# A change to a kernel

A Trainium2 kernel in Tile. Each change is traced through the code before it is run; then its result is given, and at the end why.

## The inputs

From the reference program:

~~~python
kernel_name = 'mk_conv_attn_hybrid_d4_conv_nhwc256_0fd46f'
~~~

The reference program's inputs, by name, type and shape:

~~~text
x: float32 [4, 32, 32, 256]
L0_conv_ln1_g: float32 [256]
L0_conv_ln1_b: float32 [256]
L0_conv_w_in: float32 [256, 512]
L0_conv_b_in: float32 [512]
L0_conv_conv_w: float32 [3, 3, 1, 512]
L0_conv_conv_b: float32 [512]
L0_conv_w_x: float32 [512, 144]
L0_conv_w_dt: float32 [16, 512]
L0_conv_dt_bias: float32 [512]
L0_conv_A_log: float32 [512, 64]
L0_conv_D_skip: float32 [512]
L0_conv_ln2_g: float32 [512]
L0_conv_ln2_b: float32 [512]
L0_conv_w_out: float32 [512, 256]
L0_conv_b_out: float32 [256]
L1_conv_w1: float32 [1, 1, 256, 128]
L1_conv_b1: float32 [128]
L1_conv_g1: float32 [128]
L1_conv_be1: float32 [128]
L1_conv_m1: float32 [128]
L1_conv_v1: float32 [128]
L1_conv_w2: float32 [3, 3, 4, 128]
L1_conv_b2: float32 [128]
L1_conv_g2: float32 [128]
L1_conv_be2: float32 [128]
L1_conv_m2: float32 [128]
L1_conv_v2: float32 [128]
L1_conv_w3: float32 [1, 1, 128, 256]
L1_conv_b3: float32 [256]
L2_attn_edge_index: int32 [2, 69632]
L2_attn_Wq: float32 [256, 256]
L2_attn_bq: float32 [256]
L2_attn_Wk: float32 [256, 256]
L2_attn_bk: float32 [256]
L2_attn_Wv: float32 [256, 256]
L2_attn_bv: float32 [256]
L2_attn_Wo: float32 [256, 256]
L2_attn_bo: float32 [256]
L2_attn_gamma: float32 [256]
L2_attn_beta: float32 [256]
L2_ffn_router_w: float32 [8, 256]
L2_ffn_w1: float32 [8, 256, 256]
L2_ffn_b1: float32 [8, 256]
L2_ffn_w2: float32 [8, 256, 256]
L2_ffn_b2: float32 [8, 256]
L3_attn_W_in: float32 [256, 1024]
L3_attn_b_in: float32 [1024]
L3_attn_W_conv: float32 [512, 512]
L3_attn_b_conv: float32 [512]
L3_attn_A_log: float32 [512, 16]
L3_attn_W_bc: float32 [512, 32]
L3_attn_b_bc: float32 [32]
L3_attn_W_dt: float32 [512, 512]
L3_attn_b_dt: float32 [512]
L3_attn_W_out: float32 [512, 256]
L3_attn_b_out: float32 [256]
L3_ffn_gate_w: float32 [256, 8]
L3_ffn_gate_b: float32 [8]
L3_ffn_W1: float32 [8, 256, 512]
L3_ffn_b1: float32 [8, 512]
L3_ffn_W2: float32 [8, 512, 256]
L3_ffn_b2: float32 [8, 256]
~~~

## The kernel

This version passes the check below. Parts that the changes do not touch are left out, as marked.

~~~python
from contextlib import ExitStack
import concourse.bass as bass
import concourse.tile as tile
from concourse import mybir
from concourse.masks import make_block_diagonal, make_identity
F32 = mybir.dt.float32
BF16 = mybir.dt.bfloat16
I32 = mybir.dt.int32
AF = mybir.ActivationFunctionType
ALU = mybir.AluOpType
AX = mybir.AxisListType
PSUM = bass.MemoryType.PSUM
DRAM = bass.MemoryType.DRAM
P = 128
NB = 4
L = 1024
TB = L // P
C = 256
DI = 512
DC = DI // P
HEADS, HD = 8, 32
NEXP = 8
NEG = -1.0e30
SCATTERS = ((0, 64), (64, 96), (96, 160), (160, 288), (288, 544))
SCANS = ((0, 0), (0, 1), (3, 0), (0, 2), (3, 1), (0, 3), (3, 2), (3, 3))
STAGES = (
    ("front", 0, None), ("front", 1, None), ("front", 2, None), ("front", 3, None), ("middle", 0, (0, 0)),
    ("middle", 1, (0, 1)), ("middle", 2, (0, 2)), ("middle", 3, (0, 3)), ("last", 0, (3, 0)),
    ("last", 1, (3, 1)), ("last", 2, (3, 2)),
)
SAFE = 40.0
SORTS = 2
AHEAD = 12
LATEST = 5
OWN, EARLY = 9.6, 10
LEAD, LAG, TICKS = 0.0, 4.0, 2
VEC_PACKS = (
    (
        ("L0_conv_ln1_g", 2), ("L0_conv_ln1_b", 2), ("L0_conv_b_in", 4), ("L0_conv_conv_w", 36),
        ("L0_conv_conv_b", 4), ("L0_conv_dt_bias", 4), ("L0_conv_D_skip", 4), ("L0_conv_ln2_g", 4),
        ("L0_conv_ln2_b", 4), ("L1_conv_b1", 1), ("L1_conv_g1", 1), ("L1_conv_be1", 1),
        ("L1_conv_m1", 1), ("L1_conv_v1", 1), ("L1_conv_b2", 1), ("L1_conv_g2", 1),
        ("L1_conv_be2", 1), ("L1_conv_m2", 1), ("L1_conv_v2", 1), ("L2_attn_bq", 2),
        ("L2_attn_bk", 2), ("L2_attn_bv", 2), ("L3_attn_b_in", 8), ("L3_attn_b_conv", 4), ("L3_attn_b_dt", 4),
    ),
    (("L2_ffn_b1", 16), ("L3_ffn_b1", 32)),
)
def columns(x):
    n = 1
    for k in x.shape[1:]:
        n *= k
    return n
def matmul_us(out, lhsT=None, rhs=None, **_):
    if lhsT is None:
        lhsT = out
    us = 0.46e-3 * columns(out)
    if lhsT.dtype != BF16:
        us = max(4 * us, 0.3)
    if out.shape[0] <= 32:
        return us / 4
    return us / 2 if lhsT.shape[0] <= 32 else us
def by_columns(per, fixed, of=0):
    def us(*args, **kw):
        x = args[of] if len(args) > of else next(iter(kw.values()))
        return fixed + per * 1e-3 * columns(x)
    return us
class Metered:
    COST = {
        "tensor": {"matmul": matmul_us, "transpose": lambda out, *_: 0.3},
        "vector": {
            "tensor_tensor": by_columns(1.18, 0.06), "scalar_tensor_tensor": by_columns(1.5, 0.06),
            "tensor_scalar": by_columns(1.0, 0.06), "tensor_copy": by_columns(1.0, 0.06),
            "tensor_tensor_scan": by_columns(2.23, 0.0), "tensor_reduce": by_columns(1.0, 0.1, 1),
            "reciprocal": by_columns(6.5, 0.1), "bn_stats": by_columns(1.3, 0.06, 1),
            "bn_aggr": lambda *_: 0.18,
        },
        "scalar": {"activation": by_columns(0.95, 0.18), "copy": by_columns(0.95, 0.18)},
        "gpsimd": {
            "tensor_tensor": by_columns(2.3, 0.06), "memset": by_columns(1.0, 0.1),
            "indirect_dma_start": lambda **_: 1.0,
        },
    }
    def __init__(self, what, clock, name=None):
        self.what, self.clock, self.name = what, clock, name
    def __getattr__(self, key):
        got = getattr(self.what, key)
        if self.name is None:
            return Metered(got, self.clock, key) if key in self.COST else got
        cost = self.COST[self.name].get(key)
        if cost is None:
            return got
        def run(*args, **kw):
            self.clock[self.name] += cost(*args, **kw)
            return got(*args, **kw)
        return run
class Hybrid:
    def __init__(self, ctx, tc, a, out):
        self.ctx, self.tc, self.nc, self.a = ctx, tc, tc.nc, a
        self.out = out.rearrange("b h w c -> (b h w) c")
        nc = self.nc
        self.const = const = ctx.enter_context(tc.tile_pool(name="const", bufs=1))
        self.dram = ctx.enter_context(tc.tile_pool(name="dram", bufs=1, space=DRAM))
        self.ident = const.tile([P, P], F32, name="ident")
        make_identity(nc, self.ident)
        self.identb = const.tile([P, P], BF16, name="identb")
        nc.vector.tensor_copy(self.identb, self.ident)
        order = const.tile([P, NEXP], I32, name="order")
        nc.gpsimd.iota(order, pattern=[[-1, NEXP]], base=NEXP, channel_multiplier=0)
        self.order = const.tile([P, NEXP], F32, name="orderf")
        nc.vector.tensor_copy(self.order, order)
        self.eps = {}
        for e in (1e-5, 1e-3):
            self.eps[e] = const.tile([P, 1], F32, name=f"eps{len(self.eps)}")
            nc.vector.memset(self.eps[e], e)
        self.x0 = const.tile([P, TB, C], F32, name="x0")
        nc.sync.dma_start(self.x0, self.image(a["x"].rearrange("b h w c -> (b h w) c"), 0))
        self.w_in0 = self.weight(const, "L0_conv_w_in", 2)
        self.mem = {}
# ... lines 119 to 123 left out
    def side_psum(self, pool):
        self.psum, self.turn = pool, 0
    def ps(self, name, shape=(P, 512), dtype=F32):
        self.turn += 1
        tag, bufs = (("s", 2), ("s", 2), ("acc", 1))[self.turn % 3]
        return self.psum.tile(list(shape), dtype, tag=tag, name=name, bufs=bufs)
    def pipe(self, items, *steps, cost=1.0, cut=False):
        items = list(items)
# ... lines 132 to 138 left out
    def load_vectors(self):
        nc, a = self.nc, self.a
        self.vec = {}
        with self.tc.tile_pool(name="vstage", bufs=1) as sp, self.tc.tile_pool(
            name="vpsum", bufs=1, space=PSUM
        ) as pp:
            for n, pack in enumerate(VEC_PACKS):
                rows = sum(k for _, k in pack)
                stage = sp.tile([rows, P], F32, name=f"vstage{n}")
# ... lines 148 to 158 left out
                ps = pp.tile([P, rows], F32, name=f"vps{n}")
                nc.tensor.transpose(ps, stage, self.ident[:rows, :rows])
                cols = self.const.tile([P, rows], F32, name=f"cols{n}")
# ... lines 162 to 166 left out
    def rows(self, name):
# ... lines 168 to 170 left out
    def weight(self, pool, name, chunks, src=None):
        src = self.a[name] if src is None else src
        w = pool.tile([P, chunks, src.shape[-1]], F32, name="w_" + name)
        self.nc.sync.dma_start(w, src.rearrange("(k p) n -> p k n", p=P))
        return w
    def rstd(self, pool, var, eps, n, tag):
# ... lines 177 to 182 left out
        nc.scalar.activation(r, r, AF.Exp, scale=-0.5)
        w = pool.tile([P, n], F32, tag=tag + "_w", name=tag + "_w")
        nc.vector.tensor_tensor(w, r, r, ALU.mult)
        nc.vector.tensor_tensor(w, w, v, ALU.mult)
        nc.vector.tensor_scalar(w, w, -0.5, 1.5, ALU.mult, ALU.add)
        nc.vector.tensor_tensor(r, r, w, ALU.mult)
# ... lines 189 to 191 left out
    def norm(self, pool, src, n, out, tag):
# ... lines 193 to 196 left out
            nc.vector.bn_stats(st, src[:, j, :])
            nc.vector.bn_aggr(mv[:, j, :], st)
        yield from self.pipe(range(n), stats, cost=0.8)
        r = self.rstd(pool, mv[:, :, 1], 1e-5, n, tag)
        yield 0.8
        b = pool.tile([P, n], F32, tag=tag + "_b", name=tag + "_b")
        nc.vector.scalar_tensor_tensor(b, mv[:, :, 0], -1.0, r, ALU.mult, ALU.mult)
        yield 0.5
        for j in range(n):
            nc.scalar.activation(
                out[:, j, :], src[:, j, :], AF.Identity, bias=b[:, j : j + 1], scale=r[:, j : j + 1]
            )
            if j % 4 == 3:
                yield 0.7
    def turned(self, src, n, dst, gain=None):
        nc = self.nc
        def one(item):
            c, g = item
            ps = self.ps("ps_tr")
            for k in range(4):
                nc.tensor.transpose(
                    ps[:, k * P : (k + 1) * P], src[:, 4 * g + k, c * P : (c + 1) * P], self.ident
                )
            to = dst[:, c, g * 512 : (g + 1) * 512]
            if gain is None:
                nc.scalar.copy(to, ps)
            else:
                nc.scalar.activation(
                    to, ps, AF.Identity, bias=gain[1][:, c : c + 1], scale=gain[0][:, c : c + 1]
                )
        yield from self.pipe([(c, g) for c in range(2) for g in range(n // 4)], one, cost=0.8)
    def add_rows(self, dst, row, n):
        for j in range(0, n, 2):
            self.nc.gpsimd.tensor_tensor(
                dst[:, j : j + 2, :], dst[:, j : j + 2, :],
                row.unsqueeze(1).to_broadcast([P, 2, C]), ALU.add,
            )
            yield 0.6
    def mm(self, ps, w, src, chunks, cols):
        for k in range(chunks):
            self.nc.tensor.matmul(
                ps, lhsT=w(k), rhs=src[:, k, cols], start=(k == 0), stop=(k == chunks - 1)
            )
    def scan_setup(self, stage, psum, name, n):
        nc, pool = self.nc, self.const
        G = P // n
        units = DI // G
        cols = pool.tile([P, units], F32, name="A_" + name)
        flat = self.a[name].rearrange("(u g) n -> u (g n)", g=G)
        for k in range(0, units, P):
            m = min(P, units - k)
            raw = stage.tile([m, P], F32, name=f"Ar{k}_" + name)
            nc.sync.dma_start(raw, flat[k : k + m, :])
            ps = psum.tile([P, P], F32, tag="pre", name="ps_A")
            nc.tensor.transpose(ps[:, :m], raw, self.ident[:m, :m])
            nc.scalar.activation(cols[:, k : k + m], ps[:, :m], AF.Exp)
        nc.vector.tensor_scalar(cols, cols, -1.0, None, ALU.mult)
        spread = pool.tile([3 * 32, 32 // G, P], BF16, name="spread_" + name)
        for s in range(3):
            rows = slice(32 * s, 32 * s + 32)
            nc.vector.tensor_copy(
                spread[rows].rearrange("p i (g n) -> p (i g) n", n=n),
                self.ident[rows, rows].unsqueeze(2).to_broadcast([32, 32, n]),
            )
        mine = stage.tile([P, G], F32, name="mine_" + name)
        nc.vector.tensor_reduce(
            mine, self.ident.rearrange("p (g n) -> p g n", n=n), AX.X, ALU.add
        )
        collect = pool.tile([P, 32 // G, 32], F32, name="collect_" + name)
        nc.gpsimd.memset(collect, 0.0)
        for i in range(32 // G):
            nc.vector.tensor_copy(collect[:, i, G * i : G * i + G], mine)
        return cols, spread, collect
    def scans(self, mp, psum):
        nc = self.nc
        units = []
        for scan in SCANS:
            G = P // self.states[scan[0]]
            units += [
                (scan, d, c, i, j)
# ... lines 277 to 283 stand in the diff
            if k >= len(units):
                return
            scan, d, c, i, j = units[k]
            if (c, i, j) != (0, 0, 0):
                return
            n = self.states[scan[0]]
            self.need(scan, d)
            if d == 0:
                bct = self.mem["bc", *scan]
                pair = []
                for t in range(2):
                    x = mp.tile([P, L], F32, tag=f"rows{t}", name=f"rows{t}", bufs=2)
                    for g in range(P // n):
                        nc.sync.dma_start(x[g * n : (g + 1) * n, :], bct[t * n : (t + 1) * n, :])
                    pair.append(x)
                rows[scan] = pair
            S = mp.tile([3 * 32, 4, L], BF16, tag="S", name="S", bufs=2)
            for s in range(3):
                nc.sync.dma_start(
                    S[32 * s : 32 * s + 32, :, :],
                    self.mem["parts", *scan, d][s].rearrange("(j p) t -> p j t", p=32),
                )
            chunks[scan, d] = S
        def chunks_ahead(k):
            if k + AHEAD < len(units) and units[k + AHEAD][2:] == (0, 0, 0):
                waiting.append(k + AHEAD)
            while waiting:
                scan, d = units[waiting[0]][:2]
                if waiting[0] - k > LATEST and ("parts", *scan, d) not in self.ready:
                    break
                chunk(waiting.pop(0))
        def spread(k, what, to):
            scan, d, c, i, j = units[k]
            n = self.states[scan[0]]
            G = P // n
            for g in range(G):
                r = 64 * c + 32 * j + G * i + g
                nc.sync.dma_start(
                    to[g * n : (g + 1) * n, :],
                    self.mem[what, *scan, d][r : r + 1, :].to_broadcast([n, L]),
                )
        def load(k):
            if k >= len(units) or k in own:
                return
# ... lines 328 to 344 stand in the diff
        def make(k):
            if k + EARLY - 3 in own:
                scan, d, c, i, j = units[k + EARLY - 3]
                G = P // self.states[scan[0]]
                a, h = own[k + EARLY - 3]
                col = (d * P + 64 * c + 32 * j) // G + i
                nc.scalar.activation(a, a, AF.Exp, scale=self.tables[scan[0]][0][:, col : col + 1])
                self.real.gpsimd.tensor_tensor(h, h, rows[scan][0], ALU.mult)
            if k + EARLY - 5 in own:
                a, h = own[k + EARLY - 5]
                self.real.gpsimd.tensor_tensor_scan(h, a, h, 0.0, ALU.mult, ALU.add)
            if k + EARLY - 8 in own:
                a, h = own[k + EARLY - 8]
                self.real.gpsimd.tensor_tensor(h, h, rows[units[k + EARLY - 8][0]][1], ALU.mult)
                state[k + EARLY - 8] = h
        def decay(k):
            if k >= len(units) or k in own:
                return
            scan, d, c, i, j = units[k]
            G = P // self.states[scan[0]]
            col = (d * P + 64 * c + 32 * j) // G + i
            nc.scalar.activation(
                state[k], state[k], AF.Exp, scale=self.tables[scan[0]][0][:, col : col + 1]
            )
        def first(k):
            if k >= len(units) or k in own:
                return
            scan, d, c, i, j = units[k]
            spread = self.tables[scan[0]][1]
            G = P // self.states[scan[0]]
            ps = psum.tile([P, L], F32, tag="x", name="ps_rep", bufs=2)
            for g in range(2):
                cols = slice(g * 512, (g + 1) * 512)
                nc.tensor.matmul(
                    ps[:, cols], lhsT=spread[:, i, :], rhs=chunks[scan, d][:, 2 * c + j, cols],
                    start=True, stop=True,
                )
            state[k] = (state[k], ps)
        def pair(k):
            nonlocal y
            scan, d, c, i, j = units[k]
            n = self.states[scan[0]]
            per = 32 * n // P
            collect = self.tables[scan[0]][2]
            if i == 0:
                y = psum.tile([P, 512], F32, tag="y", name="ps_y", bufs=1)
            h = [state.pop(k - 1), state.pop(k)]
            for g in range(2):
                for j in range(2):
                    at = 32 * (2 * g + j)
                    nc.tensor.matmul(
                        y[at : at + 32, :], lhsT=collect[:, i, :],
                        rhs=h[j][:, g * 512 : (g + 1) * 512],
                        start=(i == 0), stop=(i == per - 1), tile_position=(0, at),
                    )
            if i == per - 1:
                yo = mp.tile([P, 512], F32, tag="yo", name="yo", bufs=2)
                nc.scalar.copy(yo, y)
                to = self.keep(("y", *scan, d, c), [64, L])
                for g in range(2):
                    nc.sync.dma_start(to[:, g * 512 : (g + 1) * 512], yo[64 * g : 64 * g + 64, :])
                if d == DC - 1 and c == 1:
                    self.done.add(scan)
        for k in range(AHEAD):
            chunk(k)
        for k in range(4):
            load(k)
        decay(0)
        decay(1)
        first(0)
        for k in range(len(units) + 6):
            chunks_ahead(k)
            choose(k + EARLY)
            load(k + 4)
            first(k + 1)
            decay(k + 2)
            make(k)
            if k < len(units) and k not in own:
                a, inp = state.pop(k)
                B, Cm = rows[units[k][0]]
                nc.vector.tensor_tensor(inp, inp, B, ALU.mult)
            yield
            if k < len(units) and k not in own:
                h = mp.tile([P, L], F32, tag="h", name="h", bufs=7)
                nc.vector.tensor_tensor_scan(h, a, inp, 0.0, ALU.mult, ALU.add)
                nc.gpsimd.tensor_tensor(h, h, Cm, ALU.mult)
                state[k] = h
            if k % 2 == 1 and 4 <= k < len(units) + 4:
                pair(k - 4)
            yield
    def need(self, scan, d):
        late = False
        while ("parts", *scan, d) not in self.ready:
            if self.advance() is None:
                raise RuntimeError(f"{scan} waits for a stage that waits for it")
            late = True
            for _ in range(0 if self.sorted else SORTS):
                next(self.mask_work, None)
        if late:
            self.clock.update(dict.fromkeys(self.clock, max(self.clock.values())))
    def advance(self):
        if self.stage is None:
            can = [x for x in self.todo if x[2] is None or x[2] in self.done]
            if not can:
                return None
            self.todo.remove(can[0])
            self.stage = getattr(self, can[0][0])(can[0][1])
        cost = next(self.stage, None)
        if cost is None:
            self.stage = None
            return 0.0
        return cost
    def run(self):
        self.done, self.ready = set(), set()
        self.todo, self.stage = list(STAGES), None
        nc, tc = self.nc, self.tc
        with tc.tile_pool(name="scan", bufs=1) as mp, tc.tile_pool(
            name="scps", bufs=1, space=PSUM
        ) as psum, tc.tile_pool(name="sdps", bufs=1, space=PSUM) as side, tc.manual_schedule():
            self.side_psum(side)
# ... lines 465 to 474 stand in the diff
                    if max(clock.values()) > clock["vector"] + LEAD or self.advance() is None:
                        break
            while self.advance() is not None:
                pass
            self.nc = nc
        assert not self.todo
        with tc.tile_pool(name="lps", bufs=2, space=PSUM) as pp:
            self.side_psum(pp)
            for _ in self.last(NB - 1):
                pass
    def steps(self, fp, key, w, src, chunks, bias, u):
        nc = self.nc
        for d in range(DC):
            self.keep(("dt", *key, d), [P, L])
            self.keep(("dtu", *key, d), [P, L])
            self.keep(("parts", *key, d), [3, P, L], BF16)
        got = {}
        def tile2(tag, bufs):
            return fp.tile([P, 512], F32, tag="sp_" + tag, name="sp_" + tag, bufs=bufs)
        def project(item):
            d, g = item
            got[item] = ps = self.ps("ps_dt")
            self.mm(ps, lambda k: w(k, d), src, chunks, slice(g * 512, (g + 1) * 512))
            r, e, l = (tile2(t, n) for t, n in (("r", 3), ("e", 2), ("l", 3)))
            nc.scalar.activation(r, ps, AF.Relu, bias=bias[:, d : d + 1])
            nc.scalar.activation(e, ps, AF.Abs, bias=bias[:, d : d + 1])
            self.log_table()
            nc.scalar.activation(e, e, AF.Exp, scale=-1.0)
            nc.scalar.activation(ps, e, AF.Identity, bias=1.0)
            nc.scalar.activation(l, ps, AF.Ln)
            got[item] = r, e, ps, l
        def add(item):
            d, g = item
            r, e, one, l = got[item]
            nc.vector.scalar_tensor_tensor(e, one, -1.0, e, ALU.add, ALU.subtract)
            nc.gpsimd.tensor_tensor(l, l, e, ALU.subtract)
            nc.gpsimd.tensor_tensor(r, l, r, ALU.add)
            nc.gpsimd.tensor_tensor(l, r, u[:, d, g * 512 : (g + 1) * 512], ALU.mult)
        def split(item):
            d, g = item
            r, _, _, x = got[item]
            nc.sync.dma_start(self.mem["dt", *key, d][:, g * 512 : (g + 1) * 512], r)
            nc.sync.dma_start(self.mem["dtu", *key, d][:, g * 512 : (g + 1) * 512], x)
            X = fp.tile([P, 3, 512], BF16, tag="parts", name="parts", bufs=3)
            rest = tile2("x", 2)
            nc.scalar.copy(X[:, 0, :], x)
            nc.vector.tensor_tensor(rest, x, X[:, 0, :], ALU.subtract)
            nc.scalar.copy(X[:, 1, :], rest)
            got[item] = rest, X
        def low(item):
            rest, X = got[item]
            nc.gpsimd.tensor_tensor(X[:, 2, :], rest, X[:, 1, :], ALU.subtract)
        def store(item):
            d, g = item
            _, X = got.pop(item)
            nc.sync.dma_start(
                self.mem["parts", *key, d][:, :, g * 512 : (g + 1) * 512].rearrange("s p t -> p s t"), X
            )
            if g == 1:
                self.ready.add(("parts", *key, d))
        yield from self.pipe(
            [(d, g) for d in range(DC) for g in range(2)], project, add, split, low, store, cost=3.0
        )
    def prepare0(self, st, psum):
        nc, vec = self.nc, self.vec
        w_out = self.weight(st, "L0_conv_w_out", DC)
        self.bout0 = self.rows("L0_conv_b_out")
        ps = psum.tile([P, C], F32, tag="pre", name="ps_b")
        for d in range(DC):
            nc.tensor.matmul(
                ps,
                lhsT=vec["L0_conv_ln2_b"][:, d : d + 1].to_broadcast([P, P]),
                rhs=w_out[:, d, :],
                start=(d == 0),
                stop=(d == DC - 1),
            )
        nc.vector.tensor_tensor(self.bout0, self.bout0, ps, ALU.add)
        for d in range(DC):
            nc.vector.tensor_scalar(
                w_out[:, d, :], w_out[:, d, :], vec["L0_conv_ln2_g"][:, d : d + 1], None, ALU.mult
# ... lines 555 to 557 left out
        ps = psum.tile([P, C], F32, tag="pre", name="ps_m")
# ... lines 559 to 566 left out
    def front(self, b):
# ... lines 568 to 570 left out
        with tc.tile_pool(name=f"f{b}", bufs=1, side="right") as op:
# ... lines 572 to 575 left out
            with tc.tile_pool(name=f"fa{b}", bufs=1, side="right") as fp:
                if b == 0:
                    x = self.x0
                else:
                    x = fp.tile([P, TB, C], F32, name="x0")
# ... lines 581 to 592 left out
                def inward(item):
                    d, g, k = item
                    pad = pads[d % 2]
                    if g < 0:
# ... lines 597 to 611 left out
                        for k in range(5 * h, 5 + 4 * h):
                            col = k * DC + d
                            nc.scalar.activation(
                                diag[:, k, :], self.ident, AF.Copy,
                                scale=vec["L0_conv_conv_w"][:, col : col + 1],
# ... lines 617 to 642 left out
            with tc.tile_pool(name=f"fb{b}", bufs=1, side="right") as fp:
# ... lines 644 to 669 left out
    def back0(self, b, tb):
        nc, tc, vec = self.nc, self.tc, self.vec
        with tc.tile_pool(name=f"k{b}", bufs=1, side="right") as sp:
# ... lines 673 to 682 left out
            for d in range(DC):
                nc.vector.scalar_tensor_tensor(
                    y[:, d, :], u[:, d, :], vec["L0_conv_D_skip"][:, d : d + 1], y[:, d, :],
                    ALU.mult, ALU.add,
# ... lines 687 to 710 left out
            def add(j):
                nc.vector.scalar_tensor_tensor(
                    tb[:, j, :], got.pop(j)[:, :C], r[:, j : j + 1], tb[:, j, :], ALU.mult, ALU.add
                )
            yield from self.pipe(range(TB), project, add, cost=1.7)
    def prepare1(self, st, psum):
        nc, vec = self.nc, self.vec
        G, CG = 32, 4
        self.b3 = self.rows("L1_conv_b3")
# ... lines 720 to 723 left out
        rep = st.tile([CG, G, CG], F32, name="rep")
        nc.vector.tensor_copy(rep, self.ident[:CG, :CG].unsqueeze(1).to_broadcast([CG, G, CG]))
        w2 = st.tile([P, 9, P], F32, name="w2")
        for g in range(3):
            ps = psum.tile([P, 512], F32, tag="pre5", name="ps_w2")
# ... lines 729 to 735 left out
            nc.vector.tensor_tensor(
# ... lines 737 to 739 left out
                ALU.mult,
# ... lines 741 to 743 left out
        for i in "12":
# ... lines 745 to 748 left out
            nc.vector.tensor_tensor(inv, inv, vec["L1_conv_g" + i], ALU.mult)
            s = self.const.tile([P, 1], F32, name="shift" + i)
            nc.vector.tensor_tensor(s, vec["L1_conv_b" + i], vec["L1_conv_m" + i], ALU.subtract)
            nc.vector.scalar_tensor_tensor(s, s, inv, vec["L1_conv_be" + i], ALU.mult, ALU.add)
            self.scale1.append(inv)
            self.shift1.append(s)
    def layer1(self, b, tb):
        nc, tc = self.nc, self.tc
        with tc.tile_pool(name=f"l1{b}", bufs=1, side="right") as fp:
# ... lines 758 to 768 left out
            def down(g):
                ps = self.ps("ps_h1")
                self.mm(ps, lambda k: w1[:, k, :], xT, 2, slice(g * 512, (g + 1) * 512))
                nc.scalar.activation(
                    pad[:, 1 + 16 * g : 17 + 16 * g, 1:33],
                    ps.rearrange("p (h w) -> p h w", w=32),
                    AF.Relu, bias=self.shift1[0], scale=self.scale1[0],
# ... lines 776 to 778 left out
            def conv(item):
# ... lines 780 to 792 left out
                if k == 8:
                    nc.scalar.activation(
                        h2[:, g * 512 : (g + 1) * 512], ps, AF.Relu,
                        bias=self.shift1[1], scale=self.scale1[1],
# ... lines 797 to 810 left out
    def mask_prepare(self):
# ... lines 812 to 815 left out
        self.mask = self.ctx.enter_context(
            tc.tile_pool(name="maskd", bufs=1, space=DRAM)
# ... lines 818 to 822 left out
        with tc.tile_pool(name="mprep", bufs=1) as mp:
            neg = mp.tile([P, 2048], F32, name="neg")
            nc.gpsimd.memset(neg, NEG)
            ends = mp.tile([P, 2, ne], F32, name="ends")
            raws = []
            for a in range(2):
                raw = mp.tile([P, full + 1, P], I32, tag="raw", name="raw", bufs=2)
# ... lines 830 to 838 left out
            for a, raw in enumerate(raws):
                rawf = mp.tile([P, full + 1, P], F32, tag="rawf", name="rawf", bufs=2)
# ... lines 841 to 852 left out
            wrap = mp.tile([P, 2, ne], F32, name="wrap")
            nc.vector.tensor_scalar(wrap, ends, 0.0, float(L), ALU.is_lt, ALU.mult)
            nc.vector.tensor_tensor(ends, ends, wrap, ALU.add)
            ok = mp.tile([P, 2, ne], F32, name="ok")
            nc.vector.tensor_scalar(ok, ends, 0.0, None, ALU.is_ge)
            nc.vector.tensor_scalar(wrap, ends, float(L), None, ALU.is_lt)
            nc.vector.tensor_tensor(ok, ok, wrap, ALU.mult)
            nc.vector.tensor_tensor(ok[:, 0, :], ok[:, 0, :], ok[:, 1, :], ALU.mult)
            nc.vector.tensor_scalar(ends, ends, 0.0, float(L), ALU.max, ALU.min)
            lin = mp.tile([P, ne], F32, name="lin")
            nc.vector.scalar_tensor_tensor(
                lin, ends[:, 1, :], float(L), ends[:, 0, :], ALU.mult, ALU.add
            )
            nc.vector.scalar_tensor_tensor(lin, lin, 1.0, ok[:, 0, :], ALU.add, ALU.mult)
            cnt = mp.tile([P, 1], F32, name="cnt")
# ... lines 868 to 870 left out
            top = mp.tile([1, 1], F32, name="top")
            nc.vector.tensor_reduce(top, ps[:1, :], AX.X, ALU.max)
            more = mp.tile([1, len(SCATTERS)], F32, name="more")
# ... lines 874 to 876 left out
            order = mp.tile([P, ne], F32, name="sorted")
# ... lines 878 to 883 left out
            nc.vector.tensor_scalar(lin, order, 0.0, 2.0 * L * L, ALU.is_le, ALU.mult)
# ... lines 885 to 889 left out
    def scatter(self):
# ... lines 891 to 901 left out
        for i, (first, end) in enumerate(SCATTERS):
# ... lines 903 to 908 left out
            clock = dict(self.clock)
# ... lines 910 to 913 left out
            self.clock.update(clock)
# ... lines 915 to 920 left out
    def prepare2(self, st, psum):
        nc, vec = self.nc, self.vec
        self.gamma, self.beta, self.bo = (self.rows("L2_attn_" + n) for n in ("gamma", "beta", "bo"))
        wo = self.weight(st, "L2_attn_Wo", 2)
        ps = psum.tile([P, C], F32, tag="pre", name="ps_bo")
# ... lines 926 to 933 left out
        nc.vector.tensor_scalar(self.bq, vec["L2_attn_bq"], self.isq, None, ALU.mult)
# ... lines 935 to 942 left out
    def attention(self, b, tb):
        nc, tc, vec = self.nc, self.tc, self.vec
        with tc.tile_pool(name=f"at{b}", bufs=1, side="right") as op:
# ... lines 946 to 951 left out
            with tc.tile_pool(name=f"aa{b}", bufs=1, side="right") as fp:
# ... lines 953 to 956 left out
                def project(item):
# ... lines 958 to 961 left out
                    nc.scalar.activation(
                        dst[:, c, cols], ps, AF.Identity, bias=bias[:, c : c + 1], scale=sc
# ... lines 964 to 987 left out
            with tc.tile_pool(name=f"ab{b}", bufs=1, side="right") as fp:
                yield from self.shift(fp, qT, kT, mT)
            with tc.tile_pool(name=f"ac{b}", bufs=1, side="right") as fp:
# ... lines 991 to 993 left out
                for nh in range(2):
# ... lines 995 to 997 left out
                    for hp in range(4):
                        yield from self.heads(fp, raw, sums, qT, kT, v, maskT, mT, nh, hp)
                        if hp % 2:
# ... lines 1001 to 1003 left out
                            nc.gpsimd.tensor_tensor(
                                raw[:, c, :], raw[:, c, :], sums[:, c, :], ALU.mult
# ... lines 1006 to 1008 left out
    def shift(self, fp, qT, kT, mT):
# ... lines 1010 to 1027 left out
        ps = self.ps("ps_n3", (P, 2, P))
# ... lines 1029 to 1033 left out
        nc.vector.tensor_tensor(most[:, 0:1], most[:, 0:1], most[:, 1:2], ALU.mult)
        nc.vector.tensor_scalar(most[:, 0:1], most[:, 0:1], SAFE * SAFE, None, ALU.is_lt)
        nc.vector.tensor_scalar(most[:, 0:1], most[:, 0:1], -1.0, 1.0, ALU.mult, ALU.add)
# ... lines 1037 to 1045 left out
        clock = dict(self.clock)
# ... lines 1047 to 1050 left out
        self.clock.update(clock)
        yield 1.0
    def row_max(self, fp, qT, kT, mT):
# ... lines 1054 to 1061 left out
        def scores(item):
# ... lines 1063 to 1065 left out
            for i in range(2):
                rows = slice(64 * (hp % 2) + 32 * i, 64 * (hp % 2) + 32 * i + 32)
                nc.tensor.matmul(
                    two[i], lhsT=qT[rows, hp // 2, nb * P : (nb + 1) * P],
                    rhs=kT[rows, hp // 2, cols], start=True, stop=False,
# ... lines 1071 to 1106 left out
    def heads(self, fp, raw, sums, qT, kT, v, maskT, mT, nh, hp):
# ... lines 1108 to 1110 left out
        acc = self.psum.tile([P, 512], F32, tag="acc", name="ps_at", bufs=1)
        got = {}
        def scores(kb):
            two = [self.psum.tile([P, 512], F32, tag="s", name="ps_sc", bufs=2) for _ in range(2)]
            rows = [slice(at + 32 * i, at + 32 * i + 32) for i in range(2)]
            for i in range(2):
                nc.tensor.matmul(
                    two[i], lhsT=kT[rows[i], c, kb * P : (kb + 1) * P], rhs=qT[rows[i], c, qs],
                    start=True, stop=False,
                )
            for i in range(2):
                nc.tensor.matmul(
                    two[i], lhsT=self.onesb[rows[i], :], rhs=mT[rows[i], c, qs],
# ... lines 1124 to 1130 left out
            for i in range(2):
                nc.scalar.activation(p[:, i, :], two[i], AF.Exp)
# ... lines 1133 to 1145 left out
    def attended(self, fp, tb, nh, att, xa, wo):
# ... lines 1147 to 1161 left out
        yield from self.pipe(range(2), project, add, cost=1.7)
        yield from self.norm(fp, y, 4, y, "lny")
        for j in range(0, 4, 2):
            yj, tj = y[:, j : j + 2, :], tb[:, nh * 4 + j : nh * 4 + j + 2, :]
            nc.gpsimd.tensor_tensor(yj, yj, self.gamma.unsqueeze(1).to_broadcast([P, 2, C]), ALU.mult)
# ... lines 1167 to 1169 left out
    def prepare_moe(self, st, psum):
# ... lines 1171 to 1174 left out
        ):
            wr = self.const.tile([P, 2, NEXP], F32, name=f"wr{which}")
            if a[router].shape[0] == NEXP:
                raw = st.tile([NEXP, C], F32, name=f"raw{which}")
                nc.sync.dma_start(raw, a[router])
                ps = psum.tile([P, C], F32, tag="pre", name="ps_r")
# ... lines 1181 to 1195 left out
    def moe(self, which, b, tb):
# ... lines 1197 to 1202 left out
        with tc.tile_pool(name=f"m{which}{b}", bufs=1, side="right") as op:
# ... lines 1204 to 1212 left out
            with tc.tile_pool(name=f"mg{which}{b}", bufs=1, side="right") as gp:
# ... lines 1214 to 1248 left out
                def last(j):
# ... lines 1250 to 1259 left out
                yield from self.pipe(range(TB // 2), last, add, cost=1.0)
# ... lines 1261 to 1285 left out
            def two(item):
# ... lines 1287 to 1294 left out
                for s in range(2):
                    m = 4 * g + 2 * i + s
                    nc.vector.scalar_tensor_tensor(
                        tb[:, m, :], ps[:, s, :], cw[:, m, e : e + 1], tb[:, m, :],
                        ALU.mult, ALU.add,
# ... lines 1300 to 1308 left out
    def route(self, gp, lg, cw, renorm):
# ... lines 1310 to 1320 left out
        nc.scalar.activation(lg, lg, AF.Exp)
# ... lines 1322 to 1325 left out
        nc.vector.tensor_tensor(lg, lg, wide(sm), ALU.mult)
        yield 0.5
        def best(probs, tag):
# ... lines 1329 to 1332 left out
            nc.vector.tensor_tensor(
                hot, hot, self.order.unsqueeze(1).to_broadcast(full), ALU.mult
# ... lines 1335 to 1341 left out
        nc.vector.scalar_tensor_tensor(rest, one, -2.0, lg, ALU.mult, ALU.add)
# ... lines 1343 to 1345 left out
        nc.vector.tensor_tensor(cw, lg, one, ALU.mult)
        if renorm:
# ... lines 1348 to 1350 left out
            nc.vector.tensor_tensor(cw, cw, wide(sm), ALU.mult)
        yield 0.5
    def front3(self, b, tb):
# ... lines 1354 to 1356 left out
        with tc.tile_pool(name=f"g{b}", bufs=1, side="right") as op:
# ... lines 1358 to 1362 left out
            with tc.tile_pool(name=f"ga{b}", bufs=1, side="right") as fp:
                xm = fp.tile([P, DC, L], F32, name="xm")
                w_cv = self.weight(fp, "L3_attn_W_conv", DC)
                with tc.tile_pool(name=f"gb{b}", bufs=1, side="right") as ip:
# ... lines 1367 to 1424 left out
            with tc.tile_pool(name=f"gc{b}", bufs=1, side="right") as fp:
# ... lines 1426 to 1437 left out
    def back3(self, b, tb):
        nc, tc = self.nc, self.tc
        with tc.tile_pool(name=f"h{b}", bufs=1, side="right") as sp:
# ... lines 1441 to 1448 left out
            for d in range(DC):
                for g in range(2):
                    cols = slice(g * 512, (g + 1) * 512)
                    nc.gpsimd.tensor_tensor(y[:, d, cols], y[:, d, cols], gate[:, d, cols], ALU.mult)
# ... lines 1453 to 1468 left out
    def prepare(self):
        nc, tc = self.nc, self.tc
        with tc.tile_pool(name="prep", bufs=1, side="right") as st, tc.tile_pool(
            name="preps", bufs=2, space=PSUM
        ) as psum:
            self.states = {0: 64, 3: 16}
            self.tables = {
                0: self.scan_setup(st, psum, "L0_conv_A_log", 64),
                3: self.scan_setup(st, psum, "L3_attn_A_log", 16),
            }
            self.prepare0(st, psum)
            self.prepare1(st, psum)
            self.prepare2(st, psum)
            self.bout3 = self.rows("L3_attn_b_out")
            self.prepare_moe(st, psum)
    def middle(self, b):
        with self.tc.tile_pool(name=f"t{b}", bufs=1, side="right") as tp:
# ... lines 1486 to 1491 left out
    def last(self, b):
        with self.tc.tile_pool(name=f"e{b}", bufs=1, side="right") as tp:
# ... lines 1494 to 1535 left out
~~~

## The check

Each version is built for the chip and then run in the instruction-level simulator with its race detector on. The run must end, and the outputs must be finite and agree with the reference within bounds. A version can fail by a data race, a semaphore race, a deadlock, NaN or inf, wrong values, a read of memory that it has not written, or a refusal by the build. The simulator fills memory that was never written with NaN and refuses most reads of bytes that still belong to an earlier tile. Tile gives a tile its slot at its first write; tiles of one tag take their slots in the order in which the code first writes them, while other ready work may be reordered; a deadlock over slots is found when the kernel is built. The race detector takes semaphore waits and drains, with what follows from them, as order. Queue order serves between TensorE's matmuls and transposes, except in the row-tile case below; on another engine it does not order a compute instruction's write after an earlier compute instruction's read, whatever the distance. It also counts as data races, when nothing orders them, two engines on one PSUM bank and 32-partition quadrant, reads included; two matmuls from different row tiles of one tiling mode into one bank and quadrant; and two Pool instructions in which different Q7 cores both read or both write the same 16 partitions, the cores being counted from each operand's start partition. A wait on an engine's compute instruction covers its earlier compute instructions. Most reads of SBUF or PSUM bytes last written under another tensor's name are refused, padding included.

## Change 1, to the kernel above

~~~diff
--- before.py
+++ after.py
@@ -277,7 +277,7 @@
                 for d in range(DC) for c in range(2) for i in range(32 // G) for j in range(2)
             ]
         chunks, rows, waiting = {}, {}, []
-        own, spare, last = {}, 0.0, (0.0, 0.0)
+        own, spare = {}, 0.0
         state = {}
         y = None
         def chunk(k):
@@ -328,17 +328,15 @@
             state[k] = mp.tile([P, L], F32, tag="dA", name="dA", bufs=5)
             spread(k, "dt", state[k])
         def choose(k):
-            nonlocal spare, last
-            v, g = self.clock["vector"], self.clock["gpsimd"]
-            spare = min(spare + (v - last[0]) - (g - last[1]), 1.5 * OWN)
-            last = v, g
+            nonlocal spare
+            spare, self.unused = min(spare + self.unused, 1.5 * OWN), 0.0
             if k >= len(units) or spare < OWN or k < max(own, default=-8) + 6:
                 return
             scan, d, c, i, j = units[k]
             if k < EARLY + 6 or units[k - EARLY - 6][0] != scan:
                 return
             spare -= OWN
-            a, h = (mp.tile([P, L], F32, tag=t, name=t, bufs=1) for t in ("own_a", "own_h"))
+            a, h = (self.x0[:, i : i + 4, :].rearrange("p j c -> p (j c)") for i in (0, 4))
             spread(k, "dt", a)
             spread(k, "dtu", h)
             own[k] = a, h
@@ -465,10 +463,12 @@
             self.mask_work, self.sorted = self.mask_prepare(), False
             clock = self.clock = dict.fromkeys(Metered.COST, 0.0)
             self.real, self.nc = nc, Metered(nc, clock)
+            self.unused = 0.0
             for n, _ in enumerate(self.scans(mp, psum)):
                 if n % 2:
                     next(self.mask_work, None)
                 now = clock["vector"]
+                self.unused += max(0.0, now - LAG - clock["gpsimd"])
                 for e in clock:
                     clock[e] = max(clock[e], now - LAG)
                 for _ in range(TICKS):
~~~

### Trace

1. Hunks, in order.
- Hunk 1 drops the name `last`; no buffer is touched.
- Hunk 2 feeds `spare` from `self.unused`. It replaces the `mp` tiles of tags `own_a` and `own_h` (fp32 [128, 1024], bufs=1) with views of `self.x0`, blocks 0:4 and 4:8.
- Hunk 3 sets `self.unused = 0.0` and adds `max(0.0, now - LAG - clock["gpsimd"])` at every yield of `scans`. This changes which units enter `own`.

2. Names. `last` was read only in `choose`; the method `self.last` and the stage string are separate. The generator variable `i` in `for i in (0, 4)` is local to the generator expression, and `spread` re-reads `units[k]`. `self.unused` is set before the loop first advances `scans`.

3. Shape. `x0` is fp32 [P, TB, C] = [128, 8, 256], 8192 bytes per partition. Merging `(j c)` over four adjacent blocks gives 1024 contiguous elements: `a` holds bytes 0–4095, `h` bytes 4096–8191. They are disjoint and match `to_broadcast([n, L])`. The partition step is one row of the tile. All operands stay in SBUF, legal for GpSimd. The `scan` pool shrinks by 8 KiB.

4. Is every byte written before `make` reads it? For n = 64, G = 2, `spread` writes partitions 0–63 and 64–127; for n = 16, G = 8, eight groups of 16. Both cover 128 partitions under the name `x0`, so the `Exp` at `k + EARLY - 3 in own` reads written bytes.

5. Is the image still needed when `x0` is overwritten? The printed reader is `front`: `if b == 0: x = self.x0`, stage `("front", 0, None)`, first in `STAGES`. `choose` returns while `k < EARLY + 6`, so the earliest own unit is 16, chosen at loop trip 6. Before the loop, `chunk(0)` calls `need((0, 0), 0)`, which advances front 0 until `("parts", 0, 0, 0)` is ready. That flag is set in `store` of `steps`, which takes `u` and the projection source as inputs, so the reads that produce them are traced before trip 6. Lines 568–669 and the body of `middle` are left out, so a later read of `x0` as a residual cannot be checked. For b = 1 to 3 the image lives in pool `fa{b}`, which closes before `fb{b}` opens. The shared code on `x` for b = 0 sits in that block, ahead of the `fb` block.

6. Reuse of the single buffer, unit u. The schedule in trace order:
- trip u−10: `spread` writes `a` and `h`;
- trip u−7: `Exp` on `a`, then `h *= rows[scan][0]`;
- trip u−5: the scan reads `a`, writes `h`;
- trip u−2: `h *= rows[...][1]`, `state[u] = h`;
- `pair(k - 4)` at odd k pops `k-5` and `k-4`: odd u is read at trip u+4, even u at trip u+5.

With bufs=1 tiles, the next unit's write waited for the slot's release. With `x0`, Tile orders accesses by trace order, so the next `spread` must be traced after `pair`.

7. What does the guard allow? The visible part of the line is `k < max(own, default=-8) + 6`. If keys stay in `own`, the next unit can be u+6, chosen at trip u−4. That `spread(k, "dtu", h)` would be traced before trip u−2 and before `pair`. Concretely, u = 16: next unit 22 at trip 12, while `h` of unit 16 is multiplied at trip 14 and read at trip 21. Safe spacing needs the new trip u'−10 after u+4 or u+5, so u' ≥ u+15 (odd u) or u+16 (even u). `make` reads `own[...]` without a pop, so keys stay.

8. Does `spare` force that spacing? It is capped at 14.4, and falls to at most 4.8 after a choice; another 4.8 permits the next. Per ordinary trip the metered vector cost is 1.18·1.024+0.06 = 1.27 plus 2.23·1.024 = 2.28, total 3.55. The GpSimd cost is 2.3·1.024+0.06 = 2.42. The own work on GpSimd goes through `self.real` and is unmetered. Once the GpSimd clock lags by `LAG`, `unused` grows about 1.1 per trip, reaching 9.6 in about 9 trips, below 15. Side stages add GpSimd work, but `advance` stops at `max(clock.values()) > clock["vector"] + LEAD`. Over 4·256 + 4·64 = 1280 units, spacing of 15 or more at every choice is unlikely, and nothing printed enforces it.

9. Was the old code safe at spacing under 15? Its SP DMA into `own_h` waited for `pair` of the earlier unit, which gave correct data wherever it built. The new code has no release. Tile adds WAW and WAR waits on `x0` in trace order, so the accesses are ordered and no race follows.

10. Values. At spacing 9, unit u+9 overwrites `h` at trip u−1, multiplies by B at u+2 and scans at u+4. `pair` then reads another channel's unfinished state into `y`. The data are finite: `dt` ≥ 0 with negative A keeps the decay within 1, and `a` of u was consumed at u−5. At spacing 6 or 7, an extra `Cm` product also corrupts the later unit, still finite.

11. Weighing. Steps 2–4 close on shape, coverage and name. A late read of `x0` is unseen. The leading fault is the overwrite of `h` before `pair` reads it, fixed at trace time for any spacing under 15. It depends on the clock estimate of step 8, and a pass needs the sparser choices. The expected result is finite, wrong scan outputs.

Verdict before the run: it gives wrong values (chance of passing: 35 in 100).

### Result

The version was refused by the build.

~~~text
ValueError: I-3942: Engine Pool is invalid for TensorScalarPtr instruction. Must be DVE. A tensor_tensor_scan runs only on the Vector engine (DVE), and the compiler refuses the program. Use nc.vector.tensor_tensor_scan
  line 1504, in hybrid_kernel: k.run()
  line 467, in run: for n, _ in enumerate(self.scans(mp, psum)):
  line 419, in scans: make(k)
  line 353, in make: self.real.gpsimd.tensor_tensor_scan(h, a, h, 0.0, ALU.mult, ALU.add)
~~~

## Trying a fix

The message refuses `self.real.gpsimd.tensor_tensor_scan(h, a, h, 0.0, ALU.mult, ALU.add)` at line 353, reached from `make(k)` at line 419: the scan exists only on the Vector engine. The line predates the change, but it runs only if `k + EARLY - 5 in own`. Feeding `spare` from `self.unused` lets it reach `OWN`, so `choose` fills `own`; the earlier version passed, so it likely never did. A repair must issue this scan on Vector. Going through `nc.vector` also meters it. No other printed Pool scan exists. Two openings behind it need closing: `x0` has no slot release, so a next unit under 16 later overwrites `h` before `pair` at trip u+5; and `choose` can read `dt` and `dtu` ten trips early, before their stage has written them.

~~~diff
--- before.py
+++ after.py
@@ -331,8 +331,10 @@
             nonlocal spare
             spare, self.unused = min(spare + self.unused, 1.5 * OWN), 0.0
-            if k >= len(units) or spare < OWN or k < max(own, default=-8) + 6:
+            if k >= len(units) or spare < OWN or k < max(own, default=-8) + 16:
                 return
             scan, d, c, i, j = units[k]
             if k < EARLY + 6 or units[k - EARLY - 6][0] != scan:
+                return
+            if ("parts", *scan, d) not in self.ready:
                 return
             spare -= OWN
@@ -351,5 +353,5 @@
             if k + EARLY - 5 in own:
                 a, h = own[k + EARLY - 5]
-                self.real.gpsimd.tensor_tensor_scan(h, a, h, 0.0, ALU.mult, ALU.add)
+                nc.vector.tensor_tensor_scan(h, a, h, 0.0, ALU.mult, ALU.add)
             if k + EARLY - 8 in own:
                 a, h = own[k + EARLY - 8]
~~~

The scan moves to the engine that has it. With 16 units between own units, the next `spread` is traced at trip u+6, after `pair` at u+5 at the latest, and the ready test puts it after the stores of `dt` and `dtu`. The own path now runs to the end for the first time. Risks are the in-place scan, a late reader of `x0` in left-out lines, and a slot deadlock from the changed pacing of stages. A pass is more likely than not. Chance of passing: 77 in 100.

The patched version passed the check.

The run confirms that the scan builds on Vector and that the patched version passes in the simulator, though it was not run on a chip. The patch cures the fault for the check. It gives up the scan on Pool and spaces the own units wider. "a next unit under 16 later" is too wide: for odd u, 15 is safe, since `pair` reads `h` at u+4. No run tested the spacing or the ready test alone. "The own path now runs to the end for the first time" is an expectation: the output does not show which own units the patched version chose.

## Why change 1 failed

The rule comes from the message: `tensor_tensor_scan` is an instruction of the Vector engine only. What protected the line before was the old sum `(v - last[0]) - (g - last[1])`. It telescopes to the vector clock minus the GpSimd clock, and the clamp `max(clock[e], now - LAG)` cuts that gap to at most 4.0 at every yield, against `OWN` = 9.6. Side stages advanced after the clamp can widen the gap again before `choose` reads it, so 4.0 is not a strict bound there; that the earlier version built shows that no choice led to a traced scan. The new sum adds up what the clamp cuts off, so it grows until a choice.

On a chip. The build refuses this version, so no program exists and nothing reaches a chip.

The trace in hindsight. Step 3 said "All operands stay in SBUF, legal for GpSimd". It checked the memory, not whether GpSimd has the instruction. Its claim that the `scan` pool shrinks by 8 KiB has no support: the passing version never created the `own_a` and `own_h` tiles. Step 6 listed "the scan reads `a`, writes `h`" without naming its engine. `Metered.COST` lists `tensor_tensor_scan` under `vector` only.

Step 9 asked "Was the old code safe at spacing under 15?" and assumed that the old `choose` ever fired. It did not: one choice followed to its scan would have brought the same refusal. All of `make` was therefore newly live code.

Step 8's growth of about 1.1 per trip recounts (3.55 − 2.42) and was the activating fact. Step 6's trips are right.

The build stopped before any simulation, so no run shows the overwrite of `h` in steps 7–10, and step 11 was wrong to expect finite, wrong outputs. The hazard stands in the code all the same, and the patched version closes it with `+ 16`. Step 10 also left out spacing 8: at trip u−2 `choose` precedes `make`, so the extra `Cm` product lands on the later unit there too.

Steps 4 and 10 took the DRAM sources `dt` and `dtu` as written. `chunks_ahead` may leave a chunk waiting until five units before its use, while `choose` reads ten units ahead, so nothing in the changed version put the stores of `dt` and `dtu` before that read. The ready test closes this.

To carry over. When a change alters a trace-time condition such as `spare < OWN`, work out whether the guarded branch was ever traced in the passing version. If it was not, check each instruction in it, engine against opcode, as new code; `tensor_tensor_scan` belongs on `nc.vector`.
